# A change to a kernel

A Trainium2 kernel in raw Bass. Each change is traced through the code before it is run; then its result is given, and at the end why.

## The inputs

From the reference program:

~~~python
kernel_name = 'mk_seq_preln_d2_jaxref_r8_fc35a2'
~~~

The reference program's inputs, by name, type and shape:

~~~text
L0_attn_x: float32 [16, 256, 256]
L0_attn_wq: float32 [256, 256]
L0_attn_wk: float32 [256, 256]
L0_attn_wv: float32 [256, 256]
L0_attn_wo: float32 [256, 256]
L0_ffn_w_gate_up: float32 [2048, 256]
L0_ffn_w_down: float32 [256, 1024]
L1_attn_Wq: float32 [256, 256]
L1_attn_bq: float32 [256]
L1_attn_Wk: float32 [256, 64]
L1_attn_bk: float32 [64]
L1_attn_Wv: float32 [256, 64]
L1_attn_bv: float32 [64]
L1_attn_Wo: float32 [64, 256]
L1_attn_bo: float32 [256]
L1_ffn_Wg: float32 [8, 256]
L1_ffn_W1: float32 [8, 176, 256]
L1_ffn_W2: float32 [8, 176, 256]
L1_ffn_W3: float32 [8, 256, 176]
~~~

## The kernel

This version passes the check below. Parts that the changes do not touch are left out, as marked.

~~~python
from contextlib import ExitStack
import numpy as np
import concourse.bass as bass
from concourse import mybir
F32 = mybir.dt.float32
F32R = mybir.dt.float32r
BF16 = mybir.dt.bfloat16
ALU = mybir.AluOpType
ACT = mybir.ActivationFunctionType
AX = mybir.AxisListType
P = 128
NSEQ, T, E = 16, 256, 256
NT = T // P
# ... lines 14 to 20 left out
NB = 8
BT = 4
BN = BT * P
W0 = 3 * E
WB_CHUNK = (2 * INTER0 * NC + INTER0 // P * E) // NSEQ
WD_CHUNK = (2 * INTER1 * NC + INTER1 // P * E) // NSEQ
WMAX = WD_CHUNK * NSEQ
# ... lines 28 to 31 left out
def live(seq):
    return not isinstance(seq, int) or 0 <= seq < NSEQ
class Attn:
    def __init__(self, layer):
        self.layer = layer
        self.H = 16 if layer == 0 else 4
# ... lines 38 to 42 left out
        self.RB = 2 if layer == 0 else 1
        self.RH = 16 if layer == 0 else 8
        self.RC = self.RH * HD
        self.NCH = self.RC // P
        self.DEPTH = 50 if layer == 0 else 48
# ... lines 48 to 52 left out
        return (g, "A", [4 * g + 2 * r, 4 * g + 2 * r + 1]) if r < 2 else (g, "B", [4 * g + i for i in range(4)])
def build(nc, x_in, wqkv0, wo0, w_ff0, wq1, wkv1, bq1, bkv1, wo1, bo1, w_moe, w_gate,
          c_cos, c_sin, c_ident, c_mask, c_tri, c_sel, c_pick, out):
    ctx = ExitStack()
    with ctx:
        def sb(name, shape, dt=F32):
            return ctx.enter_context(nc.sbuf_tensor(name, shape, dt))
        x = sb("x_res", [P, NSEQ * NT, E])
        wff_hi = sb("wff_hi", [P, WMAX], F32R)
        wff_lo = sb("wff_lo", [P, WMAX], F32R)
        wat_hi = sb("wat_hi", [P, NC * (W0 + E)], F32R)
        wat_lo = sb("wat_lo", [P, NC * (W0 + E)], F32R)
        wstage = sb("wstage", [P, WD_CHUNK])
        cos = sb("cos", [P, NT, HD])
        sin = sb("sin", [P, NT, HD])
        ident = sb("ident", [P, P])
        identb = sb("identb", [P, P], BF16)
        maskb = sb("maskb", [P, 4, P], BF16)
        half = sb("minus_half", [P, BT])
        bias = sb("bias_rows", [64, 2 * E], F32R)
        ones = sb("ones_rows", [64, P], F32R)
        wg_hi = sb("wg_hi", [P, NC * NEXP], F32R)
        wg_lo = sb("wg_lo", [P, NC * NEXP], F32R)
        tri = sb("tri", [P, NEXP, NEXP])
        mv = sb("mv", [P, BT, 2])
        st = sb("st", [P, BT, 6])
        rs = sb("rs", [P, 2, BT])
        nmr = sb("nmr", [P, BT])
        ps = [ctx.enter_context(nc.psum_tensor(f"bank{i}", [P, 512], F32)) for i in range(8)]
        setup = Names()
        setup.tick = ctx.enter_context(nc.semaphore("su_tick"))
        setup.x_first = ctx.enter_context(nc.semaphore("su_x_first"))
# ... lines 85 to 90 stand in the diff
        setup.raw1 = ctx.enter_context(nc.semaphore("su_raw1"))
        setup.sum1 = ctx.enter_context(nc.semaphore("su_sum1"))
        setup.hi1 = ctx.enter_context(nc.semaphore("su_hi1"))
        setup.lo1 = ctx.enter_context(nc.semaphore("su_lo1"))
        setup.wg = ctx.enter_context(nc.semaphore("su_wg"))
        phase = Names()
        phase.done = ctx.enter_context(nc.semaphore("ph_done"))
        wf = Names()
        wf.in0 = ctx.enter_context(nc.semaphore("wf_in0"))
        wf.hi0 = ctx.enter_context(nc.semaphore("wf_hi0"))
        wf.lo0 = ctx.enter_context(nc.semaphore("wf_lo0"))
        wf.in1 = ctx.enter_context(nc.semaphore("wf_in1"))
        wf.hi1 = ctx.enter_context(nc.semaphore("wf_hi1"))
        wf.lo1 = ctx.enter_context(nc.semaphore("wf_lo1"))
        dram = [nc.dram_tensor(f"scr{b}{p}", [2, 2 * P, T], F32, kind="Internal").ap() for b in range(2) for p in range(2)]
        dram_m = [nc.dram_tensor(f"scrm{p}", [16, 2, T], F32, kind="Internal").ap() for p in range(2)]
        def wqkv_at(w, layer, c, c0, n):
            base = c * W0 if layer == 0 else c * E
            return w[:, base + c0:base + c0 + n]
        def wo_at(w, layer, c):
            base = NC * W0 + c * E if layer == 0 else NC * E
            return w[0:P if layer == 0 else 64, base:base + E]
        def end_of_phase(eng, n):
            eng.drain().then_inc(phase.done, 1)
            eng.wait_ge(phase.done, 5 * n)
        def plain(eng):
            eng.sem_inc(setup.tick, 1)
        def attention(L, region, block_no):
            A = Attn(L)
            H, NG, HB, U, QC = A.H, A.NG, A.HB, A.U, A.QC
            R = region
            S = Names()
            S.ln_st = ctx.enter_context(nc.semaphore(f"a{L}_ln_st"))
            S.ln_mv = ctx.enter_context(nc.semaphore(f"a{L}_ln_mv"))
            S.ln_rs = ctx.enter_context(nc.semaphore(f"a{L}_ln_rs"))
            S.xn = ctx.enter_context(nc.semaphore(f"a{L}_xn"))
# ... lines 127 to 162 left out
            xn = R.xn[L]
# ... lines 164 to 168 left out
            def pe_xT(pe, s, bank):
                pe.wait_ge(S.xn, s * 2 + 2)
                for c in range(NC):
                    for j in range(NT):
                        mm = pe.transpose(ps[bank][:, c * T + j * P:c * T + (j + 1) * P],
                                          xn[:, j, c * P:(c + 1) * P], ident[:, :])
                mm.then_inc(S.xT_ps, 1)
            def pe_proj(pe, s, p, bank, c0, n, signal):
                pe.wait_ge(S.xT_lo, s + 1)
                for j in range(NT):
# ... lines 179 to 186 left out
            def pe_qkT(pe, s, b, bank):
                pe.wait_ge(S.r_ok, s * A.RB + b + 1)
                for c in range(A.NCH):
                    for j in range(NT):
                        mm = pe.transpose(ps[bank][:, c * T + j * P:c * T + (j + 1) * P],
                                          R.rot[:, b, j, c * P:(c + 1) * P], ident[:, :])
                mm.then_inc(S.qkT_ps, 1)
            def pe_rows(pe, s, p, u):
# ... lines 195 to 202 left out
                if kind == "A":
# ... lines 204 to 206 left out
                    for i, h in enumerate(heads):
                        b, sl = A.stack(h)
                        mm = pe.matmul(o[:, i, :], R.Q[b:b + 48, p, sl, P:T], R.K[b:b + 48, p, sl, :],
                                       start=False, stop=True, skip_group_check=True)
                else:
# ... lines 212 to 214 left out
                    for i, h in enumerate(heads):
                        b, sl = A.stack(h)
                        mm = pe.matmul(o[:, i, :], R.Q[b:b + 48, p, sl, 0:P], R.K[b:b + 48, p, sl, 0:P],
                                       start=False, stop=True, skip_group_check=True)
                mm.then_inc(S.rows_ps, 1)
            def pe_mT(pe, s, p, bank):
                pe.wait_ge(S.mx, s * U + U)
                for j in range(NT):
                    mm = pe.transpose(ps[bank][0:H, j * P:(j + 1) * P], R.negm[:, p, j, 0:H], ident[:, :])
                mm.then_inc(S.m_ps, 1)
            def pe_main(pe, s, p, u):
# ... lines 226 to 233 left out
                for i, h in enumerate(heads):
# ... lines 235 to 239 left out
                    mm = pe.matmul(o, R.K[b:b + A.DEPTH, p, sl, keys], R.Q[b:b + A.DEPTH, p, sl, queries],
# ... lines 241 to 244 left out
            def pe_av(pe, s, p, g):
# ... lines 246 to 252 left out
                for kt in range(2):
                    for i in range(4):
                        h = 4 * g + i
                        o = ps[4][32 * i:32 * i + 32, c0 + kt * P:c0 + T]
                        rhs = R.prob[:, pg, 0:3:2, i, :] if kt == 0 else R.prob[:, pg, 1, i, :]
# ... lines 258 to 260 left out
            def pe_oN(pe, s, bank, tiles):
                pe.wait_ge(S.o_sb, s * A.OE + A.OE)
                for n, j in enumerate(tiles):
# ... lines 264 to 267 left out
            def pe_oT(pe, s, bank):
# ... lines 269 to 271 left out
                for c in range(max(1, QC // P)):
                    for j in range(NT):
# ... lines 274 to 276 left out
            def pe_out(pe, s, bank):
                pe.wait_ge(S.oT_lo, s + 1)
                w, nch = min(QC, P), max(1, QC // P)
                for j in range(NT):
# ... lines 281 to 288 left out
            def pe_step0(pe, t, p):
# ... lines 290 to 330 left out
                def oN():
                    if live(t - 1):
                        if live(t + 1):
                            pe.wait_ge(S.v_sb, t + 2)
                        elif live(t - 2):
# ... lines 336 to 399 left out
            def act_xn(act, s):
                act.wait_ge(S.ln_rs, s * 4 + 4)
# ... lines 402 to 405 left out
                for j in range(NT):
                    nc.scalar.activation(xn[:, j:j + 1, :], x[:, cols(2 * s + j, 1), :], ACT.Identity,
                                         bias=nmr[:, j:j + 1], scale=rs[:, 1, j:j + 1]).then_inc(S.xn, 1)
# ... lines 409 to 413 left out
            def act_v(act, s, p, bank):
# ... lines 415 to 417 left out
                nc.scalar.copy(R.v[:, p, :, 0:H, 0:HD], ps[bank][:, :]
                               .rearrange("p (j h d) -> p j h d", j=NT, h=H)).then_inc(S.v_sb, 1)
            def act_hold(act, s, p, bank):
# ... lines 421 to 423 left out
                src = ps[bank][:, :].rearrange("p (j n) -> p j n", j=NT)[:, :, 2 * QC:3 * QC]
                nc.scalar.copy(R.hold[:, p, :].rearrange("p (j n) -> p j n", j=NT), src).then_inc(S.hold, 1)
            def act_v_from_hold(act, s, p):
# ... lines 427 to 429 left out
                nc.scalar.copy(R.v[:, p, :, 0:H, 0:HD], R.hold[:, p, :]
                               .rearrange("p (j h d) -> p j h d", j=NT, h=H)).then_inc(S.v_sb, 1)
# ... lines 432 to 444 left out
            def act_exp(act, s, p, u):
# ... lines 446 to 450 left out
                if kind == "A":
                    i = heads[0] % 4
                    o = R.prob[:, pg, 0:3:2, i:i + 2, :]
                    src = ps[bank][:, :].rearrange("p (h a q) -> p a h q", h=2, a=2)
                else:
                    o = R.prob[:, pg, 1, :, :]
# ... lines 457 to 530 left out
            def v_ln(dve, s):
                if L == 0:
                    if isinstance(s, int) and s < 2:
                        dve.wait_ge(setup.x_first, 16)
                    else:
                        dve.wait_ge(setup.x_rest, 16)
                if live(s - 1):
                    dve.wait_ge(S.ln_mv, s * 2)
                for j in range(NT):
                    nc.vector.bn_stats(st[:, j, :], x[:, cols(2 * s + j, 1), :].rearrange("p a e -> p (a e)"))\
                        .then_inc(S.ln_st, 1)
                dve.wait_ge(S.ln_st, s * 2 + 2)
                if live(s - 1):
                    dve.wait_ge(S.ln_rs, (s - 1) * 4 + 4)
                plain(dve)
                for j in range(NT):
                    nc.vector.bn_aggr(mv[:, j, :], st[:, j, :]).then_inc(S.ln_mv, 1)
            def v_xT(dve, s, p, bank):
                dve.wait_ge(S.xT_hi, s + 1)
                nc.vector.tensor_tensor(R.xT_lo[:, p, :], ps[bank][:, :], R.xT_hi[:, p, :].bitcast(F32),
                                        ALU.subtract).then_inc(S.xT_lo, 1)
            def v_rope(dve, s, b, bank):
# ... lines 553 to 560 left out
                src = ps[bank][:, :].rearrange("p (j n) -> p j n", j=NT)[:, :, 0:n]\
                    .rearrange("p j (h d) -> p j h d", h=A.RH)
                o1 = R.rot[:, b, :, 0:n].rearrange("p j (h d) -> p j h d", h=A.RH)
                o2 = R.rot2[:, b, :, 0:n].rearrange("p j (h d) -> p j h d", h=A.RH)
                hd = HD // 2
                c_b = cos[:, :, :].rearrange("p j (o d) -> p j o d", o=1).to_broadcast([P, NT, A.RH, HD])
                nc.vector.tensor_tensor(o1, src, c_b, ALU.mult).then_inc(S.rope_t, 1)
                for a, z in ((0, hd), (hd, 0)):
                    s_b = sin[:, :, a:a + hd].rearrange("p j (o d) -> p j o d", o=1)\
                        .to_broadcast([P, NT, A.RH, hd])
                    nc.vector.tensor_tensor(o2[:, :, :, a:a + hd], src[:, :, :, z:z + hd], s_b,
                                            ALU.mult).then_inc(S.rope_t, 1)
            def v_qkT(dve, s, b, bank):
                dve.wait_ge(S.qkT_hi, s * A.RB + b + 1)
                n = A.NCH * T
                nc.vector.tensor_tensor(R.split[:, b, 1, 0:n], ps[bank][:, 0:n],
                                        R.split[:, b, 0, 0:n].bitcast(F32),
                                        ALU.subtract).then_inc(S.qkT_lo, 1)
# ... lines 579 to 589 left out
            def v_m(dve, s, bank):
                dve.wait_ge(S.m_hi, s + 1)
                nc.vector.tensor_tensor(m_rows(1), ps[bank][0:H, 0:T], m_rows(0).bitcast(F32),
                                        ALU.subtract).then_inc(S.m_lo, 1)
            def v_on(dve, s, bank, tiles):
# ... lines 595 to 599 left out
                for n, j in enumerate(tiles):
# ... lines 601 to 603 left out
                for n, j in enumerate(tiles):
# ... lines 605 to 609 left out
            def v_oT(dve, s, bank):
                dve.wait_ge(S.oT_hi, s + 1)
                w, n = min(QC, P), max(1, QC // P) * T
                nc.vector.tensor_tensor(R.oT_lo[0:w, 0:n], ps[bank][0:w, 0:n],
                                        R.oT_hi[0:w, 0:n].bitcast(F32), ALU.subtract).then_inc(S.oT_lo, 1)
            def v_res(dve, s, bank):
                dve.wait_ge(S.o_ps, s + 1)
                xs = x[:, cols(2 * s, 2), :]
                nc.vector.tensor_tensor(xs, ps[bank][:, :].rearrange("p (j e) -> p j e", j=NT), xs,
                                        ALU.add).then_inc(S.xr, 1)
            def v_step0(dve, t, p):
# ... lines 621 to 635 left out
                if live(t + 3):
                    v_ln(dve, t + 3)
# ... lines 638 to 657 left out
            def v_step1(dve, t, p):
# ... lines 659 to 661 left out
                if live(t + 4):
                    v_ln(dve, t + 4)
# ... lines 664 to 680 left out
            def p_ln(pool, s):
                pool.wait_ge(S.ln_mv, s * 2 + 2)
                if live(s - 1):
                    pool.wait_ge(S.xn, (s - 1) * 2 + 2)
                plain(pool)
                nc.gpsimd.tensor_scalar(rs[:, 0, 0:NT], mv[:, 0:NT, 1], EPS, None, ALU.add).then_inc(S.ln_rs, 1)
                pool.wait_ge(S.ln_rs, s * 4 + 1)
                nc.gpsimd.tensor_tensor(rs[:, 1, 0:NT], rs[:, 0, 0:NT], half[:, 0:NT], ALU.pow).then_inc(S.ln_rs, 1)
                pool.wait_ge(S.ln_rs, s * 4 + 2)
                plain(pool)
                for j in range(NT):
                    nc.gpsimd.tensor_scalar(nmr[:, j:j + 1], mv[:, j, 0:1], rs[:, 1, j:j + 1], -1.0,
                                            ALU.mult, ALU.mult).then_inc(S.ln_rs, 1)
            def p_rope(pool, s, b):
                pool.wait_ge(S.rope_t, s * (3 * A.RB) + 3 * (b + 1))
                nc.gpsimd.tensor_tensor(R.rot[:, b, :, 0:A.RC], R.rot[:, b, :, 0:A.RC],
                                        R.rot2[:, b, :, 0:A.RC], ALU.add).then_inc(S.r_ok, 1)
            def p_causal(pool, s, p, g):
                pg = (NG * p + g) % 2
                pool.wait_ge(S.ex, s * U + 3 * (g + 1))
                v = R.prob[:, pg, 0:2, :, :].rearrange("p a h q -> p (a h) q")
# ... lines 702 to 705 left out
            def p_weights(pool, n):
                chunk = WB_CHUNK if L == 0 else WD_CHUNK
                w_in, w_hi, w_lo = (wf.in0, wf.hi0, wf.lo0) if L == 0 else (wf.in1, wf.hi1, wf.lo1)
# ... lines 709 to 712 left out
                nc.gpsimd.tensor_tensor(lo, wstage[:, 0:chunk], hi.bitcast(F32), ALU.subtract).then_inc(w_lo, 1)
            def p_step0(pool, t, p):
# ... lines 715 to 722 left out
                if live(t + 3):
                    p_ln(pool, t + 3)
# ... lines 725 to 730 left out
            def p_step1(pool, t, p):
                if live(t + 4):
                    p_ln(pool, t + 4)
# ... lines 734 to 739 left out
            def sp_weights(sp, n):
                chunk = WB_CHUNK if L == 0 else WD_CHUNK
                src, w_in, w_lo = (w_ff0, wf.in0, wf.lo0) if L == 0 else (w_moe, wf.in1, wf.lo1)
                if live(n - 1):
                    sp.wait_ge(w_lo, n)
# ... lines 745 to 752 left out
            def sp_half(sp, s, hf, p):
                done = S.half1 if hf else S.half0
                for stack, srcs, lay in ((R.Q, scrq, (0, 1, 0)), (R.K, scrk, (0, 0, 1))):
                    if L == 1:
                        srcs = scrq
                    row0 = hf * HB * HD + (QC if L == 1 and stack is R.K else 0)
                    for i, r in enumerate(lay):
# ... lines 760 to 762 left out
            def sp_maxima(sp, s, p):
                sp.wait_ge(S.m_lo, s + 1)
                sp.dma_start(dram_m[p][0:H], R.msplit[0:H, :, :].bitcast(F32)).then_inc(S.m_out, 16)
                sp.wait_ge(S.m_out, s * 16 + 16)
                for hf in range(A.NH):
                    src = dram_m[p][hf * HB:(hf + 1) * HB].rearrange("h r t -> r h t")
                    sp.dma_start(R.Q[64 * hf + 48:64 * hf + 50, p, 0:HB, :].bitcast(F32), src)\
                        .then_inc(S.m_in, 16)
            def sp_step0(sp, t, p):
                q = 1 - p
                if live(t):
                    sp_maxima(sp, t, p)
                if live(t + 1):
                    if live(t - 1):
                        sp.wait_ge(S.main_ps, (t - 1) * U + U)
                    sp_half(sp, t + 1, 1, q)
                if live(t + 2):
                    sp_weights(sp, t + 2)
                    sp_out(sp, t + 2, 0, p)
                    sp_out(sp, t + 2, 1, p)
                    sp.wait_ge(S.q_out, (t + 2) * 32 + 32)
                    sp.wait_ge(S.k_out, (t + 2) * 32 + 32)
                    if live(t):
                        sp.wait_ge(S.main_ps, t * U + U // 2)
                    sp_half(sp, t + 2, 0, p)
            def sp_step1(sp, t, p):
                if live(t + 2):
                    sp_out(sp, t + 2, 0, p)
                    sp_weights(sp, t + 2)
                    sp.wait_ge(S.q_out, (t + 2) * 32 + 32)
                    if live(t):
                        sp.wait_ge(S.main_ps, t * U + U)
# ... lines 795 to 812 stand in the diff
            W1 = 2 * NM * P
            moe = L == 1
            S = Names()
            S.ln_st = ctx.enter_context(nc.semaphore(f"f{L}_ln_st"))
            S.ln_mv = ctx.enter_context(nc.semaphore(f"f{L}_ln_mv"))
            S.ln_rs = ctx.enter_context(nc.semaphore(f"f{L}_ln_rs"))
            S.xn = ctx.enter_context(nc.semaphore(f"f{L}_xn"))
            S.xT_ps = ctx.enter_context(nc.semaphore(f"f{L}_xT_ps"))
            S.xT_hi = ctx.enter_context(nc.semaphore(f"f{L}_xT_hi"))
            S.xT_lo = ctx.enter_context(nc.semaphore(f"f{L}_xT_lo"))
            S.g_ps = ctx.enter_context(nc.semaphore(f"f{L}_g_ps"))
            S.u_ps = ctx.enter_context(nc.semaphore(f"f{L}_u_ps"))
            S.silu = ctx.enter_context(nc.semaphore(f"f{L}_silu"))
            S.hh = ctx.enter_context(nc.semaphore(f"f{L}_hh"))
            S.h_hi = ctx.enter_context(nc.semaphore(f"f{L}_h_hi"))
            S.h_lo = ctx.enter_context(nc.semaphore(f"f{L}_h_lo"))
            S.dn = ctx.enter_context(nc.semaphore(f"f{L}_dn"))
            S.o_ps = ctx.enter_context(nc.semaphore(f"f{L}_o_ps"))
            S.xr = ctx.enter_context(nc.semaphore(f"f{L}_xr"))
            S.stored = ctx.enter_context(nc.semaphore(f"f{L}_stored"))
            S.sc_ps = ctx.enter_context(nc.semaphore(f"f{L}_sc_ps"))
            S.gate = ctx.enter_context(nc.semaphore(f"f{L}_gate"))
            S.tanh = ctx.enter_context(nc.semaphore(f"f{L}_tanh"))
            S.w_ok = ctx.enter_context(nc.semaphore(f"f{L}_w_ok"))
            S.wT_ps = ctx.enter_context(nc.semaphore(f"f{L}_wT_ps"))
            S.wT_hi = ctx.enter_context(nc.semaphore(f"f{L}_wT_hi"))
            S.wT_lo = ctx.enter_context(nc.semaphore(f"f{L}_wT_lo"))
            S.wb_ps = ctx.enter_context(nc.semaphore(f"f{L}_wb_ps"))
            HH = 2 if moe else 1
            def last_user(n, m, depth):
                if m >= depth:
                    return n * NM + m - depth + 1
# ... lines 845 to 851 left out
            def blk_live(n):
                return not isinstance(n, int) or 0 <= n < NB
            def pe_xT(pe, n, c):
                if c == 0:
                    pe.wait_ge(S.xn, n * BT + BT)
# ... lines 857 to 862 left out
                for j in range(BT):
                    mm = pe.transpose(ps[6][:, j * P:(j + 1) * P], R.xnF[:, j, c * P:(c + 1) * P], ident[:, :])
                mm.then_inc(S.xT_ps, 1)
            def pe_scores(pe, n, p):
                pe.wait_ge(S.xT_lo, n * NC + NC)
                for j in range(BT):
# ... lines 869 to 876 left out
            def pe_wT(pe, n):
                pe.wait_ge(S.w_ok, n + 1)
                for j in range(BT):
                    mm = pe.transpose(ps[6][0:NEXP, j * P:(j + 1) * P], R.wexp[:, j, :], ident[:, :])
                mm.then_inc(S.wT_ps, 1)
            def act_xn(act, n):
                act.wait_ge(S.ln_rs, n * (BT + 2) + BT + 2)
                if blk_live(n - 1):
                    act.wait_ge(S.xT_ps, (n - 1) * NC + NC)
                for j in range(BT):
                    nc.scalar.activation(R.xnF[:, j:j + 1, :], x[:, cols(BT * n + j, 1), :], ACT.Identity,
                                         bias=nmr[:, j:j + 1], scale=rs[:, 1, j:j + 1]).then_inc(S.xn, 1)
# ... lines 889 to 893 left out
            def act_wT(act, n, p):
# ... lines 895 to 897 left out
                nc.scalar.copy(R.wT[0:NEXP, p, :], ps[6][0:NEXP, :]).then_inc(S.wT_hi, 1)
            def v_ln(dve, n):
                for j in range(BT):
                    nc.vector.bn_stats(st[:, j, :], x[:, cols(BT * n + j, 1), :].rearrange("p a e -> p (a e)"))\
                        .then_inc(S.ln_st, 1)
                dve.wait_ge(S.ln_st, n * BT + BT)
                if blk_live(n - 1):
                    dve.wait_ge(S.ln_rs, (n - 1) * (BT + 2) + BT + 2)
                plain(dve)
                for j in range(BT):
                    nc.vector.bn_aggr(mv[:, j, :], st[:, j, :]).then_inc(S.ln_mv, 1)
            def v_xT(dve, n, p, c):
                dve.wait_ge(S.xT_hi, n * NC + c + 1)
                nc.vector.tensor_tensor(R.xF_lo[:, p, c, :], ps[6][:, :], R.xF_hi[:, p, c, :].bitcast(F32),
                                        ALU.subtract).then_inc(S.xT_lo, 1)
            NGATE = 9
            def v_rank(dve, n):
                dve.wait_ge(S.sc_ps, n + 1)
                sc = R.sc[:, :, :]
                nc.vector.tensor_copy(sc, ps[6][:, 0:BT * NEXP].rearrange("p (j e) -> p j e", j=BT))\
                    .then_inc(S.gate, 1)
                dve.wait_ge(S.gate, n * NGATE + 1)
                for j in range(BT):
# ... lines 921 to 926 left out
                tri_b = tri[:, :, :].rearrange("p e f -> p (e f)").rearrange("p (o n) -> p o n", o=1)\
                    .to_broadcast([P, BT, NEXP * NEXP])
# ... lines 929 to 933 left out
            def v_select(dve, n):
# ... lines 935 to 948 left out
                mid_b = R.mid[:, :].rearrange("p (j o) -> p j o", o=1).to_broadcast([P, BT, NEXP])
                nc.vector.tensor_tensor(R.tz[:, :, :], R.sc[:, :, :], mid_b, ALU.subtract).then_inc(S.gate, 1)
# ... lines 951 to 962 left out
            def v_wT(dve, n, p):
                dve.wait_ge(S.wT_hi, n + 1)
                nc.vector.tensor_tensor(R.wT[32:32 + NEXP, p, :], ps[6][0:NEXP, :],
                                        R.wT[0:NEXP, p, :].bitcast(F32), ALU.subtract).then_inc(S.wT_lo, 1)
            def p_ln(pool, n):
                k = BT + 2
                pool.wait_ge(S.ln_mv, n * BT + BT)
                if blk_live(n - 1):
                    pool.wait_ge(S.xn, (n - 1) * BT + BT)
                plain(pool)
                nc.gpsimd.tensor_scalar(rs[:, 0, :], mv[:, :, 1], EPS, None, ALU.add).then_inc(S.ln_rs, 1)
                pool.wait_ge(S.ln_rs, n * k + 1)
                nc.gpsimd.tensor_tensor(rs[:, 1, :], rs[:, 0, :], half[:, :], ALU.pow).then_inc(S.ln_rs, 1)
                pool.wait_ge(S.ln_rs, n * k + 2)
                plain(pool)
                for j in range(BT):
                    nc.gpsimd.tensor_scalar(nmr[:, j:j + 1], mv[:, j, 0:1], rs[:, 1, j:j + 1], -1.0,
                                            ALU.mult, ALU.mult).then_inc(S.ln_rs, 1)
# ... lines 981 to 985 left out
            def pe_up(pe, n, p, m):
# ... lines 987 to 1001 left out
                if moe:
                    if not (isinstance(n, int) and n * NM + m < 1):
                        pe.wait_ge(S.hh, (n * NM + m) * HH)
                    pe.matmul(ps[7][:, :], R.sel[:, m, :], R.wT[:, p, :], start=True, stop=True)\
# ... lines 1006 to 1027 left out
            def v_lo(dve, n, p, m):
                dve.wait_ge(S.h_hi, n * NM + m + 1)
                nc.vector.tensor_tensor(R.h_lo[:, m % 4, :], R.hf[:, turn(p, m), :], R.h_hi[:, m % 4, :].bitcast(F32),
                                        ALU.subtract).then_inc(S.h_lo, 1)
            LAG = 2
            def pe_step(pe, n, p):
                for m in range(NM):
# ... lines 1035 to 1039 left out
                    elif blk_live(n):
# ... lines 1041 to 1082 left out
            def v_step(dve, n, p):
                for m in range(NM):
# ... lines 1085 to 1087 left out
                    if blk_live(n + 1) and blk_live(n):
                        if m == PREP - 3:
                            v_ln(dve, n + 1)
                        if m in (PREP, PREP + 1):
                            v_xT(dve, n + 1, 1 - p, m - PREP)
                        if moe and m == PREP + 2:
                            v_rank(dve, n + 1)
                        if moe and m == PREP + 3:
                            v_select(dve, n + 1)
                        if moe and m == PREP + 4:
                            v_weights(dve, n + 1)
                        if moe and m == PREP + 5:
                            v_wT(dve, n + 1, 1 - p)
                    if m == LAG - 1 and blk_live(n - 1):
                        v_res(dve, n - 1)
                    if not blk_live(n) and m == LAG - 1:
                        break
            def v_res(dve, n):
                dve.wait_ge(S.dn, n * NM + NM)
                for r in range(2):
                    xs = x[:, cols(BT * n + 2 * r, 2), :]
                    nc.vector.tensor_tensor(xs, ps[4 + r][:, :].rearrange("p (j e) -> p j e", j=2), xs,
                                            ALU.add).then_inc(S.xr, 1)
            def p_step(pool, n, p):
                if blk_live(n + 1) and blk_live(n):
                    p_ln(pool, n + 1)
            def sp_step(sp, n, p):
                if moe and blk_live(n - 1):
                    if blk_live(n - 1):
                        sp.wait_ge(S.xr, (n - 1) * 2 + 2)
                    dst = out.rearrange("b (j p) e -> p (b j) e", p=P)
                    sp.dma_start(dst[:, cols(BT * (n - 1), BT), :], x[:, cols(BT * (n - 1), BT), :])\
# ... lines 1120 to 1140 stand in the diff
                    pe_xT(eng, 0, 0)
                    pe_xT(eng, 0, 1)
# ... lines 1143 to 1151 stand in the diff
            step(eng, 1, 1)
            with eng.Fori(1, NB // 2 - 1) as i:
                step(eng, i * 2, 0)
# ... lines 1155 to 1160 stand in the diff
            return attn_buffers.enter_context(nc.sbuf_tensor("a_" + name, shape, dt))
        RA = Names()
        RA.xT_hi = ra("xT_hi", [P, 2, NC * T], F32R)
        RA.xT_lo = ra("xT_lo", [P, 2, NC * T], F32R)
        RA.rot = ra("rot", [P, 2, NT, E])
        RA.rot2 = ra("rot2", [P, 2, NT, E])
        RA.split = ra("split", [P, 2, 2, NC * T], F32R)
        RA.Q = ra("Q", [P, 2, 8, T], F32R)
        RA.K = ra("K", [P, 2, 8, T], F32R)
        RA.prob = ra("prob", [P, 2, 3, 4, P])
        RA.v = ra("v", [P, 2, NT, 16, 2 * HD])
        RA.o = ra("o", [P, 4, T])
        RA.oT_hi = ra("oT_hi", [P, NC * T], F32R)
        RA.oT_lo = ra("oT_lo", [P, NC * T], F32R)
        RA.negm = ra("negm", [P, 2, NT, 16])
        RA.msplit = ra("msplit", [16, 2, T], F32R)
        RA.rinv = ra("rinv", [P, NT, 16])
        attn_buffers.close()
        RA.xn, RA.on = (RA.rot2[:, 0], RA.rot[:, 1]), RA.rot2[:, 1]
        RA.mT = RA.Q[0:64, 0, 4, :]
        RA.pick = RA.K[0:64, 0, 4:6, :].rearrange("p s (h k) -> p (s h) k", k=P)
        RA.hold = RA.o[:, 2:4, 0:NT * 4 * HD]
        def rf(name, shape, dt=F32):
            return ctx.enter_context(nc.sbuf_tensor("f_" + name, shape, dt))
        RF = Names()
        RF.xnF = rf("xnF", [P, BT, E])
        RF.xF_hi = rf("xF_hi", [P, 2, NC, BN], F32R)
        RF.xF_lo = rf("xF_lo", [P, 2, NC, BN], F32R)
        RF.sg = rf("sg", [P, 2, BN])
        RF.hf = rf("hf", [P, 2, BN])
        RF.h_hi = rf("h_hi", [P, 4, BN], F32R)
        RF.h_lo = rf("h_lo", [P, 4, BN], F32R)
        RF.sel = rf("sel", [64, INTER1 // P, P], F32R)
        RF.wT = rf("wT", [64, 2, BN], F32R)
        RF.selraw = rf("selraw", [64, INTER1 // P, P])
        RF.sc = rf("sc", [P, BT, NEXP])
        RF.gt = rf("gt", [P, BT, NEXP, NEXP])
        RF.eq = rf("eq", [P, BT, NEXP, NEXP])
        RF.rank = rf("rank", [P, BT, NEXP])
        RF.halfsel = rf("halfsel", [P, BT, NEXP])
        RF.tz = rf("tz", [P, BT, NEXP])
        RF.th = rf("th", [P, BT, NEXP])
        RF.mid = rf("mid", [P, BT])
        RF.wexp = rf("wexp", [P, BT, NEXP])
        A0 = attention(0, RA, 0)
        F0 = feed_forward(0, RF)
        A1 = attention(1, RA, 1)
        F1 = feed_forward(1, RF)
        raw0 = RA.v[:, :, :, :, :].rearrange("p a j h d -> p (a j h d)")
        NW0 = NC * (W0 + E)
        NQ1 = NC * E
        rawm = RA.rot[:, :, :, :].rearrange("p a j e -> p (a j e)")
        rawo = RA.rot2[:, :, :, :].rearrange("p a j e -> p (a j e)")
        sum1 = RA.o[:, 0:2, :].rearrange("p j e -> p (j e)")
        sumb = RA.o[:, 2:4, :].rearrange("p j e -> p (j e)")
        rawg = RA.prob[:, 0, 0, 0, :]
        pickraw = RA.prob[0:64, 1, 0, :, :]
        block = ctx.enter_context(nc.Block())
# ... lines 1219 to 1240 stand in the diff
            sp.dma_start(rawm[:, 2 * E:2 * E + 2 * P].rearrange("p (c n) -> p c n", c=NC),
                         wkv1.rearrange("(c p) n -> p c n", p=P)).then_inc(setup.raw1, 16)
            sp.dma_start(rawo[0:64, 0:E], wo1).then_inc(setup.raw1, 16)
            sp.dma_start(rawg[:, 0:NC * NEXP].rearrange("p (c n) -> p c n", c=NC),
                         w_gate.rearrange("(c p) n -> p c n", p=P)).then_inc(setup.raw1, 16)
            sp.dma_start(pickraw, c_pick).then_inc(setup.raw1, 16)
            sp.wait_ge(setup.sum1, 2)
            for row in (0, 32):
                sp.dma_start(rawo[row:row + 1, E:2 * E], bq1).then_inc(setup.raw1, 16)
# ... lines 1250 to 1256 stand in the diff
            sp.wait_ge(F1["stored"], 16 * NB)
# ... lines 1258 to 1289 stand in the diff
        @block.vector
        def _(dve):
            dve.wait_ge(setup.const, 80)
            nc.vector.tensor_copy(identb[:, :], ident[:, :]).then_inc(setup.const_cp, 1)
# ... lines 1294 to 1308 stand in the diff
            dve.drain().then_inc(setup.sum1, 1)
            dve.wait_ge(setup.raw1, 16 * 11)
            nc.vector.memset(sum1[:, :], 0.0)
            nc.vector.memset(sumb[0:64, :], 0.0)
            dve.drain().then_inc(setup.sum1, 1)
            dve.wait_ge(setup.sum1, 3)
            for c in range(NC):
                nc.vector.tensor_reduce(
                    sum1[:, c * E:c * E + 64].rearrange("p (k d) -> p k d", k=4),
                    rawm[:, c * E:(c + 1) * E].rearrange("p (k g d) -> p k d g", k=4, g=4), axis=AX.X, op=ALU.add)
                nc.vector.tensor_copy(sum1[:, c * E + 64:c * E + 192], rawm[:, 2 * E + c * P:2 * E + (c + 1) * P])
            nc.vector.tensor_reduce(sumb[0:64, 0:64].rearrange("p (k d) -> p k d", k=4),
                                    rawo[0:64, E:2 * E].rearrange("p (k g d) -> p k d g", k=4, g=4),
                                    axis=AX.X, op=ALU.add)
            nc.vector.tensor_copy(sumb[0:64, 64:192], rawo[0:64, 2 * E:2 * E + P])
            nc.vector.tensor_copy(sumb[0:64, E:2 * E], rawo[0:64, 3 * E:4 * E])
            dve.drain().then_inc(setup.sum1, 1)
            dve.wait_ge(setup.sum1, 4)
            nc.vector.tensor_copy(wat_hi[:, 0:NQ1], sum1[:, :])
            nc.vector.tensor_copy(wat_hi[0:64, NQ1:NQ1 + E], rawo[0:64, 0:E])
            nc.vector.tensor_copy(RA.pick, pickraw)
            nc.vector.tensor_copy(wg_hi[:, :], rawg[:, 0:NC * NEXP])
            nc.vector.tensor_copy(bias[:, :], sumb[0:64, :])
            dve.drain().then_inc(setup.lo1, 1)
            dve.wait_ge(setup.lo1, 1)
            nc.vector.tensor_tensor(wat_lo[:, 0:NQ1], sum1[:, :], wat_hi[:, 0:NQ1].bitcast(F32), ALU.subtract)
            nc.vector.tensor_tensor(wat_lo[0:64, NQ1:NQ1 + E], rawo[0:64, 0:E],
                                    wat_hi[0:64, NQ1:NQ1 + E].bitcast(F32), ALU.subtract)
            nc.vector.tensor_tensor(wg_lo[:, :], rawg[:, 0:NC * NEXP], wg_hi[:, :].bitcast(F32), ALU.subtract)
# ... lines 1338 to 1364 stand in the diff
    f = np.float32
    inv = (f(1.0) / np.power(f(10000.0), np.arange(0, HD, 2, dtype=f) / f(HD))).astype(f)
    ang = (np.arange(T, dtype=f)[:, None] * inv[None, :]).astype(f)
    c, s = np.cos(ang).astype(f), np.sin(ang).astype(f)
    cos = np.concatenate([c, c], 1).reshape(NT, P, HD).transpose(1, 0, 2)
    sin = np.concatenate([-s, s], 1).reshape(NT, P, HD).transpose(1, 0, 2)
    ident = np.eye(P, dtype=f)
    mask = np.where(np.arange(P)[None, :] > np.arange(P)[:, None], f(MASK), f(0.0)).astype(f)
    tri = np.broadcast_to(np.tril(np.ones((NEXP, NEXP), f), -1), (P, NEXP, NEXP))
    sel = np.zeros((64, INTER1), f)
    for e in range(NEXP):
        sel[e, e * HID:(e + 1) * HID] = 1.0
        sel[32 + e, e * HID:(e + 1) * HID] = 1.0
    sel = sel.reshape(64, INTER1 // P, P)
    pick = np.zeros((64, 4, P), f)
    for h in range(4):
        pick[h, h] = pick[32 + h, h] = 1.0
    return {k: np.ascontiguousarray(v) for k, v in
            dict(c_cos=cos, c_sin=sin, c_ident=ident, c_mask=mask, c_tri=tri, c_sel=sel, c_pick=pick).items()}
def kernel(**inputs):
    import concourse.bacc as bacc
    from concourse.bass_utils import run_bass_kernel_spmd as run
    i = {k: np.asarray(v) for k, v in inputs.items()}
    perm = np.concatenate([np.arange(0, HD, 2), np.arange(1, HD, 2)])
    def heads(w):
        return w.reshape(w.shape[0], -1, HD)[:, :, perm].reshape(w.shape[0], -1)
    def by_partition(w):
        k, n = w.shape
        return w.reshape(k // P, P, n).transpose(1, 0, 2).reshape(P, -1)
    w1 = i["L1_ffn_W1"].reshape(INTER1, E).T
    w2 = i["L1_ffn_W2"].reshape(INTER1, E).T
    w3 = i["L1_ffn_W3"].transpose(0, 2, 1).reshape(INTER1, E)
# ... lines 1397 to 1415 left out
    out = nc.dram_tensor("out", (NSEQ, T, E), F32, kind="ExternalOutput").ap()
# ... lines 1417 to 1419 left out
~~~

## The check

Each version is built for the chip and then run in the instruction-level simulator with its race detector on. The run must end, and the outputs must be finite and agree with the reference within bounds. A version can fail by a data race, a semaphore race, a deadlock, NaN or inf, wrong values, a read of memory that it has not written, or a refusal by the build. The simulator fills memory that was never written with NaN and refuses most reads of bytes that still belong to an earlier tile. The race detector takes semaphore waits and drains, with what follows from them, as order. Queue order serves between TensorE's matmuls and transposes, except in the row-tile case below; on another engine it does not order a compute instruction's write after an earlier compute instruction's read, whatever the distance. It also counts as data races, when nothing orders them, two engines on one PSUM bank and 32-partition quadrant, reads included; two matmuls from different row tiles of one tiling mode into one bank and quadrant; and two Pool instructions in which different Q7 cores both read or both write the same 16 partitions, the cores being counted from each operand's start partition. A wait on an engine's compute instruction covers its earlier compute instructions. Most reads of SBUF or PSUM bytes last written under another tensor's name are refused, padding included.

## Change 1, to the kernel above

~~~diff
--- before.py
+++ after.py
@@ -85,6 +85,7 @@
         setup.x_rest = ctx.enter_context(nc.semaphore("su_x_rest"))
         setup.w_raw = ctx.enter_context(nc.semaphore("su_w_raw"))
         setup.w_hi = ctx.enter_context(nc.semaphore("su_w_hi"))
+        setup.k_ones = ctx.enter_context(nc.semaphore("su_k_ones"))
         setup.w_lo = ctx.enter_context(nc.semaphore("su_w_lo"))
         setup.const = ctx.enter_context(nc.semaphore("su_const"))
         setup.const_cp = ctx.enter_context(nc.semaphore("su_const_cp"))
@@ -795,18 +796,29 @@
                     sp_half(sp, t + 2, 0, p)
             return dict(pe=pe_step0 if L == 0 else pe_step1, act=act_step0 if L == 0 else act_step1,
                         dve=v_step0 if L == 0 else v_step1, pool=p_step0 if L == 0 else p_step1,
-                        sp=sp_step0 if L == 0 else sp_step1, ahead=3 if L == 0 else 4, behind=2 if L == 0 else 1)
-        def run_attention(eng, layer, engine):
+                        sp=sp_step0 if L == 0 else sp_step1, ln=S, ln_tiles=NSEQ * NT, ln_smalls=NSEQ * 4,
+                        v_ln=v_ln, p_ln=p_ln, ahead=3 if L == 0 else 4, behind=2 if L == 0 else 1)
+        def first_ln(eng, engine, old, new):
+            if engine == "dve":
+                eng.wait_ge(old["ln"].ln_mv, old["ln_tiles"])
+                eng.wait_ge(old["ln"].ln_rs, old["ln_smalls"])
+                new["v_ln"](eng, 0)
+            if engine == "pool":
+                eng.wait_ge(old["ln"].xn, old["ln_tiles"])
+                new["p_ln"](eng, 0)
+        def run_attention(eng, layer, engine, following, t0=None):
             step, ahead, behind = layer[engine], layer["ahead"], layer["behind"]
             first = behind + behind % 2
             end = (NSEQ - ahead) // 2 * 2
-            for t in range(-ahead, first):
+            for t in range(-ahead if t0 is None else t0, first):
                 step(eng, t, t % 2)
             with eng.Fori(first // 2, end // 2) as i:
                 step(eng, i * 2, 0)
                 step(eng, i * 2 + 1, 1)
-            for t in range(end, NSEQ + behind):
+            for t in range(end, NSEQ + behind - 1):
                 step(eng, t, t % 2)
+            first_ln(eng, engine, layer, following)
+            step(eng, NSEQ + behind - 1, (behind - 1) % 2)
         def feed_forward(L, region):
             R = region
             NM = (INTER0 if L == 0 else INTER1) // P
@@ -1120,21 +1132,23 @@
                         .then_inc(S.stored, 16)
             def prep_first(engine, eng):
                 if engine == "dve":
-                    v_ln(eng, 0)
                     v_xT(eng, 0, 0, 0)
                     v_xT(eng, 0, 0, 1)
                     if moe:
+                        eng.wait_ge(setup.wg, 16)
+                        nc.vector.tensor_copy(R.sel[:, :, :], R.selraw[:, :, :])
+                        nc.vector.memset(R.wT[:, :, :].bitcast(F32), 0.0)
+                        eng.drain().then_inc(setup.wg, 1)
                         v_rank(eng, 0)
                         v_select(eng, 0)
                         v_weights(eng, 0)
                         v_wT(eng, 0, 0)
-                elif engine == "pool":
-                    p_ln(eng, 0)
                 elif engine == "act":
                     act_xn(eng, 0)
                     act_xT(eng, 0, 0, 0)
                     act_xT(eng, 0, 0, 1)
                     if moe:
+                        eng.wait_ge(setup.wg, 17)
                         act_tanh(eng, 0)
                         act_wT(eng, 0, 0)
                 elif engine == "pe":
@@ -1143,9 +1157,11 @@
                     if moe:
                         pe_scores(eng, 0, 0)
                         pe_wT(eng, 0)
+                        eng.wait_ge(setup.wg, 17)
             return dict(pe=pe_step, act=act_step, dve=v_step, pool=p_step, sp=sp_step, first=prep_first,
+                        ln=S, ln_tiles=NB * BT, ln_smalls=NB * (BT + 2), v_ln=v_ln, p_ln=p_ln,
                         stored=S.stored)
-        def run_feed_forward(eng, F, engine):
+        def run_feed_forward(eng, F, engine, following=None):
             step = F[engine]
             F["first"](engine, eng)
             step(eng, 0, 0)
@@ -1155,6 +1171,8 @@
                 step(eng, i * 2 + 1, 1)
             step(eng, NB - 2, 0)
             step(eng, NB - 1, 1)
+            if following:
+                first_ln(eng, engine, F, following)
             step(eng, NB, 0)
         attn_buffers = ExitStack()
         def ra(name, shape, dt=F32):
@@ -1219,22 +1237,22 @@
         @block.sync
         def _(sp):
             x_v = x_in.rearrange("b (j p) e -> p (b j) e", p=P)
+            sp.dma_start(x[:, 0:2 * NT, :], x_v[:, 0:2 * NT, :]).then_inc(setup.x_first, 16)
             for dst, src in ((cos, c_cos), (sin, c_sin)):
                 sp.dma_start(dst[:, :, :], src).then_inc(setup.const, 16)
             sp.dma_start(ident[:, :], c_ident).then_inc(setup.const, 16)
             sp.dma_start(tri[:, :, :], c_tri).then_inc(setup.const, 16)
             sp.dma_start(wstage[:, 0:P], c_mask).then_inc(setup.const, 16)
-            sp.dma_start(x[:, 0:2 * NT, :], x_v[:, 0:2 * NT, :]).then_inc(setup.x_first, 16)
             sp.dma_start(raw0[:, 0:NC * W0].rearrange("p (c n) -> p c n", c=NC),
                          wqkv0.rearrange("(c p) n -> p c n", p=P)).then_inc(setup.w_raw, 16)
             sp.dma_start(raw0[:, NC * W0:NW0].rearrange("p (c n) -> p c n", c=NC),
                          wo0.rearrange("(c p) n -> p c n", p=P)).then_inc(setup.w_raw, 16)
             sp.dma_start(x[:, 2 * NT:, :], x_v[:, 2 * NT:, :]).then_inc(setup.x_rest, 16)
             sp.wait_ge(setup.const_cp, 3)
-            sp.wait_ge(setup.w_lo, 1)
-            run_attention(sp, A0, "sp")
+            sp.wait_ge(setup.k_ones, 3)
+            run_attention(sp, A0, "sp", F0)
             end_of_phase(sp, 1)
-            run_feed_forward(sp, F0, "sp")
+            run_feed_forward(sp, F0, "sp", A1)
             end_of_phase(sp, 2)
             sp.dma_start(rawm[:, 0:2 * E].rearrange("p (c n) -> p c n", c=NC),
                          wq1.rearrange("(c p) n -> p c n", p=P)).then_inc(setup.raw1, 16)
@@ -1250,7 +1268,7 @@
                 sp.dma_start(rawo[row:row + 1, 2 * E:2 * E + P], bkv1).then_inc(setup.raw1, 16)
                 sp.dma_start(rawo[row:row + 1, 3 * E:4 * E], bo1).then_inc(setup.raw1, 16)
             sp.wait_ge(setup.lo1, 4)
-            run_attention(sp, A1, "sp")
+            run_attention(sp, A1, "sp", F1)
             end_of_phase(sp, 3)
             sp.dma_start(RF.selraw[:, :, :], c_sel).then_inc(setup.wg, 16)
             run_feed_forward(sp, F1, "sp")
@@ -1258,32 +1276,38 @@
             end_of_phase(sp, 4)
         @block.gpsimd
         def _(pool):
-            nc.gpsimd.memset(half[:, :], -0.5)
+            nc.gpsimd.memset(half[:, :], -0.5).then_inc(setup.k_ones, 1)
+            for n, b in enumerate((32, 96)):
+                pool.wait_ge(setup.k_ones, n + 1)
+                nc.gpsimd.memset(RA.K[b:b + 32, :, :, :].bitcast(F32), 1.0).then_inc(setup.k_ones, 1)
+            pool.wait_ge(setup.k_ones, 3)
+            A0["pool"](pool, -3, 1)
             pool.wait_ge(setup.w_lo, 1)
             nc.gpsimd.memset(RA.v[:, :, :, :, HD:2 * HD], 1.0)
             pool.drain().then_inc(setup.hi1, 1)
             pool.wait_ge(setup.const_cp, 3)
-            run_attention(pool, A0, "pool")
+            run_attention(pool, A0, "pool", F0, t0=-2)
             end_of_phase(pool, 1)
-            run_feed_forward(pool, F0, "pool")
+            run_feed_forward(pool, F0, "pool", A1)
             end_of_phase(pool, 2)
             nc.gpsimd.memset(RA.v[:, :, :, :, HD:2 * HD], 1.0)
             pool.drain().then_inc(setup.hi1, 1)
-            run_attention(pool, A1, "pool")
+            run_attention(pool, A1, "pool", F1, t0=1 - A1["ahead"])
             end_of_phase(pool, 3)
             run_feed_forward(pool, F1, "pool")
             end_of_phase(pool, 4)
         @block.scalar
         def _(act):
+            A0["act"](act, -3, 1)
             act.wait_ge(setup.w_raw, 32)
             nc.scalar.copy(wat_hi[:, 0:NW0], raw0[:, 0:NW0]).then_inc(setup.w_hi, 1)
             act.wait_ge(setup.hi1, 1)
-            run_attention(act, A0, "act")
+            run_attention(act, A0, "act", F0, t0=-2)
             end_of_phase(act, 1)
-            run_feed_forward(act, F0, "act")
+            run_feed_forward(act, F0, "act", A1)
             end_of_phase(act, 2)
             act.wait_ge(setup.hi1, 2)
-            run_attention(act, A1, "act")
+            run_attention(act, A1, "act", F1)
             end_of_phase(act, 3)
             run_feed_forward(act, F1, "act")
             end_of_phase(act, 4)
@@ -1294,15 +1318,13 @@
             nc.vector.tensor_copy(maskb[:, :, :], wstage[:, 0:P].rearrange("p (o n) -> p o n", o=1)
                                   .to_broadcast([P, 4, P])).then_inc(setup.const_cp, 1)
             nc.vector.memset(ones[:, :].bitcast(F32), 1.0).then_inc(setup.const_cp, 1)
+            A0["dve"](dve, -3, 1)
             dve.wait_ge(setup.w_hi, 1)
             nc.vector.tensor_tensor(wat_lo[:, 0:NW0], raw0[:, 0:NW0], wat_hi[:, 0:NW0].bitcast(F32),
-                                    ALU.subtract)
-            for b in (32, 96):
-                nc.vector.memset(RA.K[b:b + 32, :, :, :].bitcast(F32), 1.0)
-            dve.drain().then_inc(setup.w_lo, 1)
-            run_attention(dve, A0, "dve")
+                                    ALU.subtract).then_inc(setup.w_lo, 1)
+            run_attention(dve, A0, "dve", F0, t0=-2)
             end_of_phase(dve, 1)
-            run_feed_forward(dve, F0, "dve")
+            run_feed_forward(dve, F0, "dve", A1)
             end_of_phase(dve, 2)
             nc.vector.memset(rawo[0:64, E:4 * E], 0.0).then_inc(setup.sum1, 1)
             nc.vector.memset(RA.mT.bitcast(F32), 0.0)
@@ -1338,27 +1360,22 @@
             nc.vector.tensor_tensor(bias[32:64, :], sumb[32:64, :], bias[32:64, :].bitcast(F32), ALU.subtract)
             dve.drain().then_inc(setup.lo1, 3)
             dve.wait_ge(setup.lo1, 4)
-            run_attention(dve, A1, "dve")
+            run_attention(dve, A1, "dve", F1, t0=1 - A1["ahead"])
             end_of_phase(dve, 3)
-            dve.wait_ge(setup.wg, 16)
-            nc.vector.tensor_copy(RF.sel[:, :, :], RF.selraw[:, :, :])
-            nc.vector.memset(RF.wT[:, :, :].bitcast(F32), 0.0)
-            dve.drain().then_inc(setup.wg, 1)
-            dve.wait_ge(setup.wg, 17)
             run_feed_forward(dve, F1, "dve")
             end_of_phase(dve, 4)
         @block.tensor
         def _(pe):
             pe.wait_ge(setup.const_cp, 3)
+            A0["pe"](pe, -3, 1)
             pe.wait_ge(setup.w_lo, 1)
-            run_attention(pe, A0, "pe")
+            run_attention(pe, A0, "pe", F0, t0=-2)
             end_of_phase(pe, 1)
-            run_feed_forward(pe, F0, "pe")
+            run_feed_forward(pe, F0, "pe", A1)
             end_of_phase(pe, 2)
             pe.wait_ge(setup.lo1, 4)
-            run_attention(pe, A1, "pe")
+            run_attention(pe, A1, "pe", F1)
             end_of_phase(pe, 3)
-            pe.wait_ge(setup.wg, 17)
             run_feed_forward(pe, F1, "pe")
             end_of_phase(pe, 4)
 def constants():
~~~

### Trace

1. The diff, hunk by hunk.
 - A new semaphore `k_ones` is created.
 - `attention` and `feed_forward` export `ln`, `ln_tiles`, `ln_smalls`, `v_ln` and `p_ln`. `first_ln` is added. `run_attention` gains `following` and `t0`, and peels off its last step.
 - `prep_first` loses `v_ln(0)` and `p_ln(0)`, and gains the `wg` work on `R.sel` and `R.wT`.
 - `run_feed_forward` calls `first_ln` before `step(eng, NB, 0)`.
 - SP: the `x_first` DMA moves to the front, and the wait on `w_lo` becomes `k_ones` 3.
 - Pool: the memsets of `RA.K` move here, and step -3 runs early.
 - Act, DVE and PE run A0's step -3 early. DVE and Pool enter A1 at `1 - A1["ahead"]` = -3.
 - DVE's `w_lo` increment moves from a drain to the tensor_tensor. The `wg` blocks on DVE and PE before F1 are removed.

2. `k_ones`: the `half` memset gives 1, and the K memsets at 32 and 96 give 2 and 3. Each is preceded by a wait for the previous value, and 3 is awaited before `p_ln`. Pool is the only incrementer. Does a memset at partition 32 on other Q7 cores clash with its neighbours? The Trainium skill's GPSIMD page says consecutive Pool instructions are no barrier between cores. The waits at 1, 2 and 3 supply that order. SP waits for 3 before any stack DMA, so K rows reach PE after the ones. Closed.

3. `w_lo`: DVE's tensor_tensor waits for `w_hi`, reads `raw0` (that is, `RA.v`) and increments on completion. Pool's memset of `RA.v` and PE's projections wait for it. SP no longer waits for it, but SP's next writes go to `wstage`, whose mask was consumed before `const_cp` 3. What PE step -3 runs before `w_lo` lies in the left-out lines. SP's `sp_out(t + 2)` at t=-2 suits projections of sequence 0 beginning after step -3. No fault is printed.

4. Counts in `first_ln`. Attention: `ln_tiles` = 16*2 = 32, matching two `bn_aggr` and two `xn` per sequence; `ln_smalls` = 16*4 = 64, from 1+1+2. Feed-forward: 8*4 = 32 and 8*6 = 48. DVE's wait on `ln_mv` covers earlier reads of `st`; its wait on `ln_rs` covers Pool's reads of `mv`. Pool's wait on `xn` covers Act's reads of `rs` and `nmr`. Closed for the shared statistics.

5. Is x final when the early LN reads it? F0's `v_ln(0)` reads columns 0..3 after step 16, and the residuals of sequences 0 and 1 belong to steps near the start. A1's `v_ln(0)` reads columns 0..1 after F0 step 7; `v_res(0)` ran in step 1, before the `bn_aggr` of block 7 in step 6. The wait for `ln_mv` 32 covers it. Pool's early `p_ln` needs only DVE's `first_ln` and Act's old `xn`, so no cycle forms. Parity: (16+behind-1)%2 equals (behind-1)%2.

6. F1 `wg`: the DMA gives 16 and DVE's drain the 17th. Act waits for 17 before `act_wT`, so its write to `R.wT[0:NEXP]` follows the memset; `v_wT` follows `wT_hi`. PE waits for 17 before reading `R.sel`. Closed.

7. A1 start. Previously `v_ln(0)` of A1 ran in DVE's step -4, after `dve.wait_ge(setup.lo1, 4)`. It therefore held back `p_ln(0)`, `ln_rs` and Act's `xn(0)` until DVE's weight setup had finished. Now `ln_rs` of A1 is raised during F0's tail. What still holds Act? Printed on Act: `end_of_phase(act, 2)`, `act.wait_ge(setup.hi1, 2)`, `run_attention(act, A1, ...)` from t=-4. The second `hi1` increment is Pool's drain after the memset of `RA.v`, which waits for nothing from SP or DVE beyond the phase end.

8. Where does `xn(0)` land? `act_xn` waits for `ln_rs` 4 and writes `xn[:, j, ...]` with `xn = R.xn[1]` = `RA.rot[:, 1]`. `rot` is [P, 2, 2, 256], so `rot[:, 1]` is flat elements 512..1023, and j=0 is 512..767. `rawm` flattens the same `RA.rot`. After phase 2, SP issues `rawm[:, 2 * E:2 * E + 2 * P]` <- `wkv1`, which is elements 512..767: exactly tile j=0 of xn.

9. DVE then reads those bytes: `tensor_copy(sum1[:, c * E + 64:c * E + 192], rawm[:, 2 * E + c * P:...])` for c=0,1 covers 512..639 and 640..767. It does so after `raw1` 16*11 and `sum1` 3. Is Act's write ordered after that read or after the DMA? Act waits for neither `raw1`, `sum1` nor `lo1`. PE does wait for `lo1` 4, but `pe_xT` consumes xn and does not precede sequence 0's write. Lines 402 to 405 of `act_xn` and the body of `act_step1` are left out; for sequence 0 any reuse wait under `live(s - 1)` is skipped.

10. The DMA write and Act's write also have no mutual order: SP issues the DMA right after the phase barrier while Act is free after a Pool memset. Depending on timing, `wkv1` is overwritten by xn before DVE copies it, or xn by `wkv1`. The Trainium skill's overview says engines run in parallel and synchronise only through semaphores. Phase 2's barrier orders only what came before it.

11. Weighing: the statistics, `k_ones` and `wg` close. The lost indirect order between DVE's A1 weight setup and Act's `xn(0)` in `rot[:, 1]` does not close on the printed lines. It can corrupt values too, but the detector would report unordered accesses first. A data race between Act's xn write and the `wkv1` DMA or DVE's reading of it is forecast.

Verdict before the run: it fails with a data race (chance of passing: 8 in 100).

### Result

The version failed with a data race.

~~~text
RaceCondition: Single-core race (core 0)
WRITE(a_rot) without proper synchronization with prior op WRITE(a_rot) that updates su_raw1 to 32, but this WRITE only waited on su_raw1 >= 0. The prior op is SDMA packets on HWDGE queue of SP (qSPDynamicHW) engines 0,1,2,3,4,5,6,7,8,9,10,11,12,13,14,15 (#330 on engine 0).
Prior Instruction I-369 :  SP DMACopy out=[dt.float32@a_rot_set+512:[[1024, 128], [128, 2], [1, 128]]] in=[dt.float32@wkv1_set:[[128, 128], [16384, 2], [1, 128]]] queue=qSPDynamicHW mode=Copy oob_is_err=True cce_op=AluOpType.bypass single_packet=False ant_dge_precooked=True  update:S[su_raw1]+=16
Current Instruction I-2510 : ACT Activation wait:S[a1_ln_rs]>=4 out=[dt.float32@a_rot_set+512:[[1024, 128], [1, 256]]] in=[dt.float32@x_res_set:[[8192, 128], [1, 256]], dt.float32@nmr_set:[[4, 128], [1, 1]], dt.float32@rs_set+4:[[8, 128], [1, 1]], 0] func=ActivationFunctionType.Identity  update:S[a1_xn]++1
~~~

## Trying a fix

Steps 8 and 10 found this: the prior write is SP's `wkv1` DMA, raising `su_raw1` to 32, and the current one is Act's `xn(0)`, waiting only for `a1_ln_rs` 4; both start at `a_rot` element 512. Act needs DVE's final `lo1` 4, which also covers step 9's reads.

~~~diff
--- before.py
+++ after.py
@@ -1308,4 +1308,5 @@
             end_of_phase(act, 2)
             act.wait_ge(setup.hi1, 2)
+            act.wait_ge(setup.lo1, 4)
             run_attention(act, A1, "act", F1)
             end_of_phase(act, 3)
~~~

DVE reaches `lo1` 4 after waiting for `raw1` 16 * 11 and draining its reads, so Act's write to `rot[:, 1]` follows the DMAs and the copies. No printed setup step before that count needs Act after phase 2, so a deadlock is unlikely, and the early statistics stay. The remaining risk is a fault in F1's moved `wg` work or its early LN, which the first run may not have reached; their printed waits close. Chance of passing: 88 in 100.

The patched version passed the check.

The pass confirms that ordering Act after `lo1` 4 closes the reported race, and that no second fault waited behind it in the check; the patched version was not run on a chip. The patch cures the fault and keeps the early statistics. It gives up any overlap of Act's `xn(0)` with DVE's weight setup. "Act needs DVE's final `lo1` 4" is too strong: `sum1` 4 already follows the drain after the last read of `rawm`.

## Why change 1 failed

Two engines that touch the same SBUF bytes, at least one of them writing, need a semaphore path between them; the Trainium skill's overview says that engines synchronise only through semaphores. Before the change, DVE reached A1's `v_ln(0)` only after its own wait for `lo1` 4, and that order passed to Act through `ln_mv` and `ln_rs`. Act's wait for `hi1` 2 supplies none of it, since Pool raises it independently of the DMA. A chip is exposed too: either write may land last and corrupt weights or `xn`.

The trace in hindsight. Steps 7 to 10 decided it, and they hold. The message confirms the pair of writes; the pair of Act's write and DVE's read is not reported, but the printed code left it unordered as well.

Step 9 left open whether omitted lines of `act_xn` add a wait. The message shows that nothing in them ordered the write after the DMA. Step 3 rested on left-out lines of PE's step, and the pass of the patched version, which leaves that part as it was, bears it out.

To carry over. When a producer's first step is hoisted above a setup block, follow its semaphore to each consumer and check which buffers, aliased views included, the old position had kept that consumer from reading or writing during setup.
